# A change to a kernel

A Trainium2 kernel in raw Bass for eight cores. Each change is traced through the code before it is run; then its result is given, and at the end why.

## The inputs

From the reference program:

~~~python
kernel_name = 'mk_decoder_postln_d2_seqx_r8_d0ede3'
~~~

The reference program's inputs, by name, type and shape, before any split over the cores:

~~~text
x: float32 [16, 64, 512]
ctx_4096: float32 [16, 64, 512]
L0_attn_weight_qkv: float32 [6144, 512]
L0_attn_weight_proj: float32 [512, 4096]
L0_xattn_Wq: float32 [512, 512]
L0_xattn_bq: float32 [512]
L0_xattn_Wk: float32 [512, 512]
L0_xattn_bk: float32 [512]
L0_xattn_Wv: float32 [512, 512]
L0_xattn_bv: float32 [512]
L0_xattn_interference: float32 [16, 4, 4]
L0_xattn_amp: float32 [1]
L0_xattn_Wo: float32 [512, 512]
L0_xattn_bo: float32 [512]
L0_ffn_W_base: float32 [512, 512]
L0_ffn_b_base: float32 [512]
L0_ffn_W_router: float32 [8, 512]
L0_ffn_b_router: float32 [8]
L0_ffn_lora_A: float32 [8, 512, 16]
L0_ffn_lora_B: float32 [8, 16, 512]
L1_attn_Wq: float32 [4096, 512]
L1_attn_Wk: float32 [1024, 512]
L1_attn_Wv: float32 [1024, 512]
L1_attn_Wo: float32 [512, 4096]
L1_xattn_Wq: float32 [512, 512]
L1_xattn_bq: float32 [512]
L1_xattn_Wk: float32 [512, 128]
L1_xattn_bk: float32 [128]
L1_xattn_Wv: float32 [512, 128]
L1_xattn_bv: float32 [128]
L1_xattn_Wo: float32 [512, 512]
L1_xattn_bo: float32 [512]
L1_ffn_router_w: float32 [512, 16]
L1_ffn_router_b: float32 [16]
L1_ffn_router_bias: float32 [16]
L1_ffn_ew1: float32 [16, 512, 128]
L1_ffn_eb1: float32 [16, 128]
L1_ffn_ew2: float32 [16, 512, 128]
L1_ffn_eb2: float32 [16, 128]
L1_ffn_ew3: float32 [16, 128, 512]
L1_ffn_eb3: float32 [16, 512]
L1_ffn_sw1: float32 [512, 256]
L1_ffn_sb1: float32 [256]
L1_ffn_sw2: float32 [512, 256]
L1_ffn_sb2: float32 [256]
L1_ffn_sw3: float32 [256, 512]
L1_ffn_sb3: float32 [512]
~~~

## The kernel

This version passes the check below. Parts that the changes do not touch are left out, as marked.

~~~python
from contextlib import ExitStack
import numpy as np
import concourse.bass as bass
from concourse import mybir
F32 = mybir.dt.float32
F32R = mybir.dt.float32r
ALU = mybir.AluOpType
ACT = mybir.ActivationFunctionType
AX = mybir.AxisListType
CORES = 8
P = 128
SEQ_A, SEQ_B, DM = 16, 64, 512
BATCHES = SEQ_A // CORES
KC = DM // P
GROUPS, QPG, HD = 8, 4, 128
# ... lines 16 to 41 left out
class WeightStream:
    def __init__(self, nc, ctx, flat):
        self.nc, self.flat = nc, flat
        self.raw = ctx.enter_context(nc.sbuf_tensor("w_raw", [P, RAW_SLOTS, BLOCK], F32))
        self.w_hi = ctx.enter_context(nc.sbuf_tensor("w_hi", [P, SPLIT_SLOTS, BLOCK], F32R))
        self.w_lo = ctx.enter_context(nc.sbuf_tensor("w_lo", [P, SPLIT_SLOTS, BLOCK], F32R))
# ... lines 48 to 72 left out
    def high(self, act, n):
# ... lines 74 to 77 left out
        self.nc.scalar.copy(self.w_hi[:, m % SPLIT_SLOTS, 0:w], self.raw[:, n % RAW_SLOTS, 0:w]).then_inc(self.hi_done, 1)
# ... lines 79 to 83 left out
    def ready(self, pe, n):
        if n in self.split_at:
            pe.wait_ge(self.lo_done, self.split_at[n] + 1)
        else:
            self.arrived(pe, n)
    def halves(self, n, start, stop):
        s = self.split_at[n] % SPLIT_SLOTS
        return self.w_hi[:, s, start:stop], self.w_lo[:, s, start:stop]
    def columns(self, n, start, stop):
        return self.raw[:, n % RAW_SLOTS, start:stop]
class Core:
    def __init__(self, nc, ctx, d):
        self.nc, self.d = nc, d
        sb = lambda name, shape, dt=F32: ctx.enter_context(nc.sbuf_tensor(name, shape, dt))
        self.stream = WeightStream(nc, ctx, d["weights"])
        self.x = sb("x", [P, DM])
        self.xT = sb("xT", [P, KC, P])
        self.ident = sb("ident", [P, P])
        self.ctx_raw = sb("ctx_raw", [P, KC, P])
        self.bank = ctx.enter_context(nc.psum_tensor("banks", [P, 8, 512], F32))
        self.sem = lambda name: nc.alloc_semaphore(name=name)
        self.norm_semaphores = [self.sem("norm_" + name) for name in Norm.NAMES]
        self.cross_semaphores = [self.sem("cross_" + name) for name in CrossAttention.NAMES]
        self.still = sb("still", [P, P])
        self.still_set = self.sem("still_set")
        self.eps = sb("eps", [P, 1])
# ... lines 110 to 119 stand in the diff
            mm = pe.matmul(out, x[:, k, :], self.stream.columns(blocks[k // per_block], col, col + n),
                           start=start and k == 0, stop=stop and k == KC - 1, skip_group_check=True)
        return mm
    def busy(self, pe, b, n):
        for _ in range(n):
            pe.matmul(self.bank[:, b, 0:P], self.still[:], self.still[:], start=True, stop=True, skip_group_check=True)
    def residual(self, pe, out, start):
# ... lines 127 to 133 stand in the diff
        sb = lambda n, shape: ctx.enter_context(core.nc.sbuf_tensor(f"{name}_{n}", shape, F32))
# ... lines 135 to 143 stand in the diff
        nc.vector.bn_stats(self.stats[:], self.out).then_inc(self.step, 1)
        dve.wait_ge(self.step, self.CHAIN * self.i + 1)
        nc.vector.bn_aggr(self.mv[:], self.stats[:]).then_inc(self.step, 1)
        dve.wait_ge(self.step, self.CHAIN * self.i + 2)
        nc.vector.tensor_scalar(self.neg_half[:], self.mv[:, 1:2], -0.5, -0.5 * EPS, ALU.mult, ALU.add).then_inc(self.step, 1)
        dve.wait_ge(self.dev_done, self.i + 1)
        nc.vector.reciprocal(self.rstd[:], self.dev[:]).then_inc(self.step, 1)
        dve.wait_ge(self.step, self.CHAIN * self.i + 4)
        nc.vector.scalar_tensor_tensor(out=self.newton[:], in0=self.rstd[:], scalar=self.rstd[:, 0:1], in1=self.neg_half[:],
                                       op0=ALU.mult, op1=ALU.mult).then_inc(self.step, 1)
        dve.wait_ge(self.step, self.CHAIN * self.i + 5)
# ... lines 155 to 187 stand in the diff
        self.rows = rows
        self.tensors = {n: ctx.enter_context(core.nc.sbuf_tensor(f"{name}_{n}", [rows.get(n, P), w], F32)) for n, w in widths.items()}
        self.semaphore = core.sem(f"{name}_small_loaded")
        self.loaded = (self.semaphore, 16 * len(widths))
    def load(self, sp):
        for n, to in self.tensors.items():
            src = self.d[n]
            if n not in self.rows and src.shape[0] == 1:
                src = src.broadcast_to([P, src.shape[1]])
            sp.dma_start(to[:], src).then_inc(self.semaphore, 16)
    def __getitem__(self, n):
        return self.tensors[n]
class ColumnAttention:
    def __init__(self, core, ctx):
        self.core, self.nc = core, core.nc
        sb = lambda name, shape, dt=F32, where=ctx: where.enter_context(core.nc.sbuf_tensor(f"l0a_{name}", shape, dt))
# ... lines 204 to 215 left out
        names = ("xq_loaded", "mask_loaded", "keys_loaded", "x_loaded", "q_done", "qT_hi_done", "qT_lo_done", "absorbed",
# ... lines 217 to 219 left out
        (self.xq_loaded, self.mask_loaded, self.keys_loaded, self.x_loaded, self.q_done, self.qT_hi_done, self.qT_lo_done, self.absorbed,
# ... lines 221 to 225 left out
        self.wq, self.wk = {}, {}
        for g in range(GROUPS):
            if g == 0:
                self.wq[g] = [block(DM, (self.q_done, 1)) for _ in range(KC)]
                continue
            first = block(BLOCK, (self.q_done, g + 1))
            if g % 2 == 1:
                self.wk[g // 2] = block(BLOCK, (self.absorbed, KC * (g + 1)), split=True)
            self.wq[g] = [first, block(BLOCK, (self.q_done, g + 1))]
# ... lines 235 to 242 left out
        self.last = (self.out_done, 2 * GROUPS)
    def sync(self, sp):
        core, d = self.core, self.core.d
        sp.dma_start(core.xT[:].rearrange("p k n -> p (k n)"), d["xqT"]).then_inc(self.xq_loaded, 16)
        core.stream.load(sp, self.wq[5][1] + 1)
        for k in range(KC):
            sp.dma_start(self.xkT[:, k, :], d["xkT"][:, k * KEYS:(k + 1) * KEYS]).then_inc(self.keys_loaded, 16)
        sp.dma_start(core.ident[:], d["ident"]).then_inc(core.ident_loaded, 16)
        sp.dma_start(self.mask[:], d["mask0"]).then_inc(self.mask_loaded, 16)
        core.stream.load(sp, self.wq[GROUPS - 1][1] + 1)
# ... lines 253 to 256 left out
    def tensor(self, pe):
        core, bank, stream = self.core, self.core.bank, self.core.stream
        def query(g):
            wait(pe, self.qT_lo_done, g - 1)
            per_block = KC // len(self.wq[g])
            for k in range(KC):
                n = self.wq[g][k // per_block]
                if k % per_block == 0:
                    stream.ready(pe, n)
                for h in range(QPG):
                    col = k % per_block * DM + h * HD
                    mm = pe.matmul(bank[:, g % 2, h * P:(h + 1) * P], stream.columns(n, col, col + HD), core.xT[:, k, :],
                                   start=k == 0 and h == 0, stop=k == KC - 1, skip_group_check=True)
            mm.then_inc(self.q_done, 1)
        def absorb(g):
            pe.wait_ge(self.qT_lo_done, g + 1)
            stream.ready(pe, self.wk[g // 2])
            for c in range(KC):
                wait(pe, (self.qk_even_done, self.qk_odd_done)[c % 2], 2 * (g - 1) + c // 2 + 1)
                col = g % 2 * DM + c * P
                w_hi, w_lo = stream.halves(self.wk[g // 2], col, col + P)
# ... lines 278 to 289 left out
        def turn_scores(q):
# ... lines 291 to 294 left out
            for j in range(2):
                mm = pe.transpose(bank[:, 2 + q % 2, j * P:(j + 1) * P], self.sT[:, q % 2, j, :], core.ident[:])
            mm.then_inc(self.scores_turned, 1)
        def turn_probs(q):
            pe.wait_ge(self.prob_ready, q + 1)
            for j in range(2):
                mm = pe.transpose(bank[:, self.prob_bank(q), j * P:(j + 1) * P],
                                  self.prob[:, q, 4 * j:4 * j + 4, :].rearrange("p a b -> p (a b)"), core.ident[:])
            mm.then_inc(self.prob_turned, 1)
        def average(j):
            if j % 2 == 0:
                pe.wait_ge(self.pbd_front_done, j // 2 + 1)
                pe.wait_ge(self.pbd_back_done, j // 2 + 1)
                stream.ready(pe, self.rows[j // 2])
            for c in (2, 3, 0, 1):
                for r in range(2):
                    b, rows = 4 + 2 * (c // 2) + r, slice(64 * r, 64 * (r + 1))
                    if c % 2 == 0:
                        wait(pe, self.u_back_done if c == 2 else self.u_front_done, 2 * (j - 1) + r + 1)
                    col = j % 2 * DM + c * P
                    mm = pe.matmul(bank[:, b, c % 2 * 2 * P:(c % 2 + 1) * 2 * P], stream.columns(self.rows[j // 2], col, col + P)[rows],
# ... lines 316 to 319 left out
        def values(g):
            wait(pe, self.o_lo_done, g - 1)
            if g % 2 == 0:
                stream.ready(pe, self.wv[g // 2])
            for n, k in enumerate((2, 3, 0, 1)):
                if g == 0 and k % 2 == 0:
                    pe.wait_ge(self.u_back_done if k == 2 else self.u_front_done, 2 * JS)
                col = g % 2 * DM + k * P
                mm = pe.matmul(bank[:, g % 2, :], stream.columns(self.wv[g // 2], col, col + P),
# ... lines 329 to 331 left out
        def output(g):
            pe.wait_ge(self.o_lo_done, g + 1)
            for h in range(QPG):
                if h % 2 == 0:
                    stream.ready(pe, self.wo[g][h // 2])
                w_hi, w_lo = stream.halves(self.wo[g][h // 2], h % 2 * DM, (h % 2 + 1) * DM)
# ... lines 338 to 342 left out
        core.busy(pe, 7, 16)
# ... lines 344 to 375 left out
    def diagonal(self, q, i):
        r = slice(i * PAIR_KEYS, (i + 1) * PAIR_KEYS)
# ... lines 378 to 387 left out
    def next_outputs(self, g):
        blocks = [n for pair in self.wo.values() for n in pair]
        return blocks[2:3] if g == 0 else blocks[2 * g + 1:2 * g + 3]
    def scalar(self, act):
        nc, bank, stream = self.nc, self.core.bank, self.core.stream
        def read_absorbed(g):
            for c in (1, 3):
                act.wait_ge(self.absorbed, KC * g + c + 1)
                nc.scalar.copy(*self.absorbed_keys(g, c)).then_inc(self.qk_odd_done, 1)
        for g in range(GROUPS):
            act.wait_ge(self.q_done, g + 1)
            wait(act, self.absorbed, KC * (g - 1))
            nc.scalar.copy(self.qT_hi[:, g % 2], bank[:, g % 2, :]).then_inc(self.qT_hi_done, 1)
# ... lines 401 to 408 left out
        def read_probs(q):
            act.wait_ge(self.prob_turned, q + 1)
            nc.scalar.copy(*self.diagonal(q, 0))
            nc.scalar.copy(*self.diagonal(q, 1)).then_inc(self.pbd_front_done, 1)
        def read_averages(j):
            for r in range(2):
                act.wait_ge(self.averaged[4 + r], j + 1)
                nc.scalar.copy(*self.averages(j, 0, r)).then_inc(self.u_front_done, 1)
# ... lines 417 to 429 left out
        for g in range(GROUPS):
            act.wait_ge(self.o_done, g + 1)
            wait(act, self.out_done, 2 * (g - 1))
            nc.scalar.copy(*self.by_row(self.oT_hi, g)).then_inc(self.o_hi_done, 1)
# ... lines 434 to 436 left out
        nc, bank, stream = self.nc, self.core.bank, self.core.stream
# ... lines 438 to 452 left out
        nc, bank = self.nc, self.core.bank
# ... lines 454 to 518 left out
class CrossAttention:
    NAMES = ("mix_step", "k_done", "v_done", "q_done", "k_read", "v_read", "q_read", "k_turned",
# ... lines 521 to 524 left out
    def __init__(self, core, ctx, name, mixed, before, small, mix=None):
        self.core, self.nc, self.mixed, self.before, self.small, self.mix = core, core.nc, mixed, before, small, mix
# ... lines 527 to 532 left out
        sb = lambda n, shape, dt=F32: ctx.enter_context(core.nc.sbuf_tensor(f"{name}_{n}", shape, dt))
# ... lines 534 to 549 left out
        (self.mix_step, self.k_done, self.v_done, self.q_done, self.k_read, self.v_read, self.q_read,
# ... lines 551 to 554 left out
        self.once, self.past, self.norm = (1, 0, 0) if mixed else (2, DM // 32 // 2, 3)
# ... lines 556 to 558 left out
        self.wq = [block(BLOCK, (self.q_done, self.once)) for _ in range(2)]
        self.wo = [block(BLOCK, (self.out_done, self.once)) for _ in range(2)]
        self.last = (self.out_done, self.once)
    def unit(self, w, i):
        return w // 2, slice(w // 2 * self.unit_rows, (w // 2 + 1) * self.unit_rows), 2 * (w % 2) + i
    def project_keys(self, pe):
        core = self.core
        pe.wait_ge(core.ctx_loaded, 16)
        core.project(pe, core.bank[:, 0, :], self.wk, DM, source=core.ctx_raw).then_inc(self.k_done, 1)
    def project_values(self, pe, chunks=range(KC)):
        core, bank = self.core, self.core.bank
        mm = core.project(pe, bank[:, 1, 0:self.NV], self.wv, self.NV, source=core.ctx_raw, chunks=chunks)
        if chunks[-1] == KC - 1:
            mm.then_inc(self.v_done, 1)
    def turn_keys(self, pe):
        pe.wait_ge(self.k_read, self.once)
        self.turn(pe, 4, self.k_rows).then_inc(self.k_turned, 1)
    def mix_keys(self, pe):
        bank = self.core.bank
        pe.wait_ge(self.mix_step, 1 + 2 * KC)
        pe.wait_ge(self.kT_done, self.once)
        for c in range(KC):
            mm = pe.matmul(bank[:, 0, c * P:(c + 1) * P], self.mix[:, c, :], self.KT[:, c, :], start=True, stop=True, skip_group_check=True)
        mm.then_inc(self.k_mixed, 1)
    def mix_values(self, pe):
        bank = self.core.bank
        pe.wait_ge(self.vT_done, self.once)
        for c in range(KC):
            mm = pe.matmul(bank[:, 6, c * P:(c + 1) * P], self.VT[:, c, :], self.mix[:, c, :], start=True, stop=True, skip_group_check=True)
        mm.then_inc(self.v_mixed, 1)
    def turn(self, pe, b, rows):
# ... lines 590 to 596 stand in the diff
            wait(pe, self.shifted, self.past + w - 3)
            pe.wait_ge(self.q_ready, self.places + w // 2 + 1)
            for i in range(2):
                place, _, c = self.unit(w, i)
                for b in range(2):
                    mm = pe.matmul(bank[b * SB:(b + 1) * SB, w % 4, i * 4 * SB:(i + 1) * 4 * SB],
                                   self.Qunit[:, c, place, b * SB:(b + 1) * SB], self.Kmask[:, c, :, b * SB:(b + 1) * SB],
                                   start=True, stop=True, skip_group_check=True)
            mm.then_inc(self.scores_done, 1)
        def turn_probs(w):
            pe.wait_ge(self.prob_ready, self.past + w + 1)
            wait(pe, self.probT_ready, self.past + w)
            for i in range(4):
                mm = pe.transpose(pP[:, i * P:(i + 1) * P], self.prob[:, w % 4, 2 * i:2 * i + 2, :].rearrange("p a b -> p (a b)"), core.ident[:])
            mm.then_inc(self.prob_turned, 1)
        def attend(w):
            pe.wait_ge(self.probT_ready, self.past + w + 1)
            if w == 0:
                pe.wait_ge(self.v_masked, self.once)
            for i in range(2):
                _, r, c = self.unit(w, i)
                for b in range(2):
                    for pair in range(2):
                        col = pair * DM + c * P
                        mm = pe.matmul(pO[r, c, b * SB:(b + 1) * SB], self.Vmask[:, b, col + r.start:col + r.stop],
# ... lines 622 to 628 stand in the diff
        pe.wait_ge(self.q_read, self.once)
        self.turn(pe, 4, self.q_rows).then_inc(self.q_turned, 1)
        if self.mixed:
            pe.wait_ge(self.v_read, self.once)
            self.turn(pe, 5, self.v_rows).then_inc(self.v_turned, 1)
            pe.wait_ge(self.qT_done, self.once)
            for c in range(KC):
                mm = pe.matmul(bank[:, 7, c * P:(c + 1) * P], self.mix[:, c, :], self.QT[:, c, :], start=True, stop=True, skip_group_check=True)
            mm.then_inc(self.q_mixed, 1)
        pe.wait_ge(self.k_ready, self.once)
        pe.wait_ge(self.qT_done, self.once)
# ... lines 640 to 643 left out
        for w in range(self.W):
            if w + 3 < self.W:
                scores(w + 3)
            if w == 0:
                core.busy(pe, 5, 12)
# ... lines 649 to 656 left out
        core.project(pe, bank[:, 7, :], self.wo, DM, start=False, source=self.oT).then_inc(self.out_done, 1)
    def scalar_keys_rows(self, act):
        nc, bank = self.nc, self.core.bank
        act.wait_ge(self.k_done, self.once)
        nc.scalar.copy(self.k_rows[:], bank[:, 0, :]).then_inc(self.k_read, 1)
    def scalar_value_rows(self, act):
        nc, bank = self.nc, self.core.bank
        if self.mixed:
            act.wait_ge(self.v_done, self.once)
            nc.scalar.copy(self.v_rows[:], bank[:, 1, :]).then_inc(self.v_read, 1)
    def scalar_keys(self, act):
        nc, bank, stream = self.nc, self.core.bank, self.core.stream
# ... lines 669 to 678 left out
    def scalar_values(self, act):
# ... lines 680 to 682 left out
        for b in range(2):
            for m2 in range(2):
                ins = nc.scalar.copy(*self.masked_v(b, m2))
# ... lines 686 to 697 left out
    def scalar(self, act):
        nc, core, bank, stream = self.nc, self.core, self.core.bank, self.core.stream
        act.wait_ge(self.q_done, self.once)
        nc.scalar.copy(self.q_rows[:], bank[:, 2, :]).then_inc(self.q_read, 1)
# ... lines 702 to 704 left out
        def read_probT(w):
            act.wait_ge(self.prob_turned, self.past + w + 1)
            wait(act, self.av_done, self.past + w - 1)
            nc.scalar.copy(self.probT[:, w % 2].rearrange("p i n -> p (i n)"), bank[:, 4, :]).then_inc(self.probT_ready, 1)
# ... lines 709 to 718 left out
        nc.scalar.copy(self.oT[:].rearrange("p c n -> p (c n)"), bank[:, 6, :]).then_inc(self.o_done, 1)
    def vector_context(self, dve):
        nc, bank = self.nc, self.core.bank
# ... lines 722 to 727 left out
    def build_mix(self, dve):
        nc, core = self.nc, self.core
        dve.wait_ge(*self.small.loaded)
        if self.mixed:
            nc.vector.tensor_scalar(self.inter, self.inter, self.amp[:, 0:1], 0.1, ALU.mult, ALU.mult).then_inc(self.mix_step, 1)
            dve.wait_ge(self.mix_step, 1)
            for c in range(KC):
# ... lines 735 to 737 left out
                nc.vector.tensor_tensor(self.mix[:, c, :], self.mix[:, c, :], core.ident[:], ALU.add).then_inc(self.mix_step, 1)
# ... lines 739 to 741 left out
    def vector(self, dve):
        nc, core, bank = self.nc, self.core, self.core.bank
# ... lines 744 to 756 left out
        def soften(ahead, behind):
            if ahead is not None:
# ... lines 759 to 761 left out
            if behind is not None:
                dve.wait_ge(self.exp_done, self.past + behind + 1)
                nc.vector.tensor_reduce(self.total[:, behind % 4], self.prob[:, behind % 4], AX.X, ALU.add).then_inc(self.total_done, 1)
            if ahead is not None:
# ... lines 766 to 769 left out
            if behind is not None:
# ... lines 771 to 775 left out
    def gpsimd(self, pool, norm_before):
        nc, core, stream = self.nc, self.core, self.core.stream
# ... lines 778 to 780 left out
        pool.wait_ge(*norm_before.rows_turned)
# ... lines 782 to 786 left out
class LowRankExperts:
    def __init__(self, core, ctx, name, before, small):
        self.core, self.nc, self.before, self.small = core, core.nc, before, small
        sb = lambda n, shape, dt=F32: ctx.enter_context(core.nc.sbuf_tensor(f"{name}_{n}", shape, dt))
        sem = lambda n: core.sem(f"{name}_{n}")
        self.base_bias, self.router_bias, self.inv_k = small["base_bias"], small["router_bias"], small["inv_k"]
        self.z, self.top, self.run, self.weight = [sb(n, [P, E0]) for n in ("z", "top", "run", "weight")]
        self.tau = sb("tau", [P, 1])
        self.hw, self.hwT = sb("hw", [P, P]), sb("hwT", [P, P])
        names = ("x_biased", "low_rank_done", "step", "hw_done", "hw_turned", "hwT_done", "base_done", "out_done")
        (self.x_biased, self.low_rank_done, self.step, self.hw_done, self.hw_turned, self.hwT_done,
         self.base_done, self.out_done) = map(sem, names)
        block = core.stream.block
        self.w_low = [block(BLOCK, (self.low_rank_done, 1))]
# ... lines 801 to 809 stand in the diff
        pe.wait_ge(self.hw_done, 1)
        pe.transpose(bank[:, 1, 0:P], self.hw[:], core.ident[:]).then_inc(self.hw_turned, 1)
        pe.wait_ge(self.hwT_done, 1)
        stream.ready(pe, self.w_up)
        pe.matmul(bank[:, 7, :], self.hwT[:], stream.columns(self.w_up, 0, DM), start=False, stop=True,
                  skip_group_check=True).then_inc(self.out_done, 1)
    def scalar(self, act):
        nc, bank = self.nc, self.core.bank
        act.wait_ge(self.hw_turned, 1)
        nc.scalar.copy(self.hwT[:], bank[:, 1, 0:P]).then_inc(self.hwT_done, 1)
    def vector(self, dve):
        nc, bank = self.nc, self.core.bank
# ... lines 822 to 825 left out
        dve.wait_ge(self.low_rank_done, 1)
# ... lines 827 to 837 left out
    def gpsimd(self, pool, norm_before):
        nc, core = self.nc, self.core
        pool.wait_ge(*self.small.loaded)
        pool.wait_ge(*norm_before.rows_turned)
        nc.gpsimd.tensor_tensor(core.x[:], core.x[:], self.base_bias[:], ALU.add).then_inc(self.x_biased, 1)
class RowAttention:
    NQK = (QPG + 1) * P
    def __init__(self, core, ctx, before, small):
        self.core, self.nc, self.before, self.small = core, core.nc, before, small
        sb = lambda name, shape, dt=F32: ctx.enter_context(core.nc.sbuf_tensor(f"l1a_{name}", shape, dt))
# ... lines 848 to 859 left out
         self.exp_done, self.total_done, self.inv_done, self.prob_ready, self.prob_turned, self.probT_done, self.av_done,
         self.o_hi_done, self.o_lo_done, self.out_done) = map(sem, names)
        block = core.stream.block
        self.wq, self.wkv, self.wo = {}, {}, {}
        for g in range(GROUPS + 3):
            if g < GROUPS:
                self.wq[g] = [block(BLOCK, (self.proj_done, g + 1)) for _ in range(2)]
                self.wkv[g] = block(BLOCK, (self.proj_done, g + 1))
            if g >= 3:
                self.wo[g - 3] = [block(BLOCK, (self.out_done, 2 * (g - 3) + h + 1), split=True) for h in range(2)]
        self.last = (self.out_done, 2 * GROUPS)
# ... lines 871 to 877 stand in the diff
            if g != 1:
# ... lines 879 to 884 stand in the diff
                    col = k % 2 * DM + h * HD
                    pe.matmul(to[:, h * P:(h + 1) * P], stream.columns(self.wq[g][k // 2], col, col + HD), core.xT[:, k, :],
                              start=k == 0 and h == 0, stop=k == KC - 1, skip_group_check=True)
            stream.ready(pe, self.wkv[g])
            for k in range(KC):
                col = k * 2 * HD
                pe.matmul(to[:, n - P:n], stream.columns(self.wkv[g], col, col + HD), core.xT[:, k, :],
                          start=k == 0, stop=k == KC - 1, skip_group_check=True)
                mm = pe.matmul(to[:, n:n + HD], core.xT[:, k, :], stream.columns(self.wkv[g], col + HD, col + 2 * HD),
                               start=False, stop=k == KC - 1, skip_group_check=True)
            mm.then_inc(self.proj_done, 1)
# ... lines 896 to 907 left out
        def turn_probs(g):
            pe.wait_ge(self.prob_ready, g + 1)
            wait(pe, self.probT_done, g)
            for j in range(2):
                mm = pe.transpose(bank[:, 5, j * P:(j + 1) * P], self.prob[:, g % 2, 2 * j:2 * j + 2, :].rearrange("p a b -> p (a b)"),
                                  core.ident[:])
            mm.then_inc(self.prob_turned, 1)
        def attend(g):
# ... lines 916 to 918 left out
            for b in range(2):
                for odd in range(2):
                    rows = slice(odd * SB, (odd + 1) * SB)
# ... lines 922 to 926 left out
        def output(g, halves=range(2)):
            pe.wait_ge(self.o_lo_done, g + 1)
            for half in halves:
                stream.ready(pe, self.wo[g][half])
                for h in (2 * half, 2 * half + 1):
                    w_hi, w_lo = stream.halves(self.wo[g][half], h % 2 * DM, (h % 2 + 1) * DM)
# ... lines 933 to 935 left out
        project(0)
        project(1)
        pe.wait_ge(self.mask_rounded, 1)
        for g in range(GROUPS):
            scores(g)
            if g + 2 < GROUPS:
                project(g + 2)
            elif g + 2 == GROUPS:
                pe.wait_ge(self.rope_read, GROUPS)
                pe.wait_ge(self.v_done, GROUPS)
                cross.project_keys(pe)
# ... lines 947 to 950 left out
            if g == GROUPS - 1:
                output(g - 1, [1])
                cross.project_values(pe)
# ... lines 954 to 956 left out
            if g == GROUPS - 1:
                cross.turn_keys(pe)
            attend(g)
        core.busy(pe, 6, 5)
        output(GROUPS - 1)
    def scalar(self, act, cross):
        nc, bank, stream = self.nc, self.core.bank, self.core.stream
        def read_v(g):
# ... lines 965 to 967 left out
            nc.scalar.copy(self.v[:, g % 3, 0, :], v)
            nc.scalar.copy(self.v[0:SB, g % 3, 1, :], v[SB:P])
            nc.scalar.copy(self.v[SB:P, g % 3, 1, :], v[0:SB]).then_inc(self.v_done, 1)
        def read_attended(g):
            act.wait_ge(self.av_done, 2 * (g + 1))
            wait(act, self.out_done, 2 * (g - 1))
            nc.scalar.copy(*self.attended(self.oT_hi, g)).then_inc(self.o_hi_done, 1)
        act.wait_ge(*self.small.loaded)
        nc.scalar.copy(self.mask_r[:], self.small["mask"][:])
        nc.scalar.copy(self.ident_r[:], self.core.ident[:]).then_inc(self.mask_rounded, 1)
        read_v(0)
        read_v(1)
        for g in range(GROUPS):
# ... lines 981 to 986 left out
            if g == GROUPS - 2:
                cross.scalar_keys_rows(act)
            act.wait_ge(self.prob_turned, g + 1)
            wait(act, self.av_done, 2 * (g - 1))
            nc.scalar.copy(self.probT[:, g % 2].rearrange("p j n -> p (j n)"), bank[:, 5, 0:2 * P]).then_inc(self.probT_done, 1)
# ... lines 992 to 996 left out
    def vector(self, dve, cross):
        nc, bank, stream = self.nc, self.core.bank, self.core.stream
# ... lines 999 to 1047 left out
class RoutedExperts:
    STEPS = 1 + E1 // QUAD
    def __init__(self, core, ctx, name, before, small):
        self.core, self.nc, self.before, self.small = core, core.nc, before, small
        sb = lambda n, shape, dt=F32: ctx.enter_context(core.nc.sbuf_tensor(f"{name}_{n}", shape, dt))
# ... lines 1053 to 1061 left out
        names = ("x_biased", "r_done", "step", "exp_done", "gate_turned", "gateT_read", "h_done", "a1_done", "a2_done",
                 "silu_done", "hid_done", "h_turned", "hT_done", "y_done")
        (self.x_biased, self.r_done, self.step, self.exp_done, self.gate_turned, self.gateT_read, self.h_done,
         self.a1_done, self.a2_done, self.silu_done, self.hid_done, self.h_turned, self.hT_done, self.y_done) = map(sem, names)
        block = core.stream.block
        self.wr = [block(KC * P, (self.r_done, 1))]
        self.w12, self.w3 = {}, {}
        for s in range(self.STEPS + 2):
            if s < self.STEPS:
                self.w12[s] = [block(BLOCK, (self.h_done, 2 * s + 1 + (i // 2 if s else 1))) for i in range(2 if s == 0 else 4)]
            if s >= 2:
                self.w3[s - 2] = [block(BLOCK, (self.y_done, s - 1)) for _ in range(1 if s == 2 else 2)]
        self.last = (self.y_done, self.STEPS)
# ... lines 1075 to 1081 stand in the diff
            wait(pe, self.a2_done, s - 1)
            if s == 0:
                core.project(pe, bank[:, 0, :], self.w12[0], DM).then_inc(self.h_done, 2)
            else:
                core.project(pe, bank[:, s % 2, :], self.w12[s][0:2], DM).then_inc(self.h_done, 1)
                core.project(pe, bank[:, 2 + s % 2, :], self.w12[s][2:4], DM).then_inc(self.h_done, 1)
        def turn_hidden(s):
            pe.wait_ge(self.hid_done, s + 1)
            wait(pe, self.hT_done, s - 1)
            for e in range(self.columns(s)[1] // P):
                mm = pe.transpose(bank[:, 4 + s % 2, e * P:(e + 1) * P], self.hid[:, s % 2, e * P:(e + 1) * P], core.ident[:])
            mm.then_inc(self.h_turned, 1)
        def output(s):
            pe.wait_ge(self.hT_done, s + 1)
            n = self.columns(s)[1] // P
            for e in range(n):
                if e % 2 == 0:
                    stream.ready(pe, self.w3[s][e // 2])
                mm = pe.matmul(bank[:, 7, :], self.hT[:, s % 2, e * P:(e + 1) * P],
# ... lines 1101 to 1107 stand in the diff
        for s in range(self.STEPS):
            if s + 2 < self.STEPS:
                hidden(s + 2)
            if s + 1 < self.STEPS:
                turn_hidden(s + 1)
            if s == 0:
                pe.wait_ge(self.x_biased, 1)
                core.residual(pe, bank[:, 7, :], True)
                pe.wait_ge(self.step, self.GATE_STEPS)
                pe.transpose(bank[0:E1, 6, P:2 * P], self.gate[:], core.ident[:]).then_inc(self.gate_turned, 1)
            output(s)
            if s == 0:
                pe.wait_ge(self.gateT_read, 1)
                pe.matmul(bank[:, 7, :], self.gateT[:], self.b3[:], start=False, stop=False, skip_group_check=True)
    def scalar(self, act):
        nc, bank = self.nc, self.core.bank
        act.wait_ge(self.step, 3)
        nc.scalar.activation(self.score[:], self.score[:], ACT.Exp).then_inc(self.exp_done, 1)
        for s in range(self.STEPS):
# ... lines 1127 to 1131 left out
            nc.scalar.copy(self.hT[:, s % 2, 0:n], bank[:, 4 + s % 2, 0:n]).then_inc(self.hT_done, 1)
            if s == 1:
                act.wait_ge(self.gate_turned, 1)
                nc.scalar.copy(self.gateT[:], bank[0:E1, 6, P:2 * P]).then_inc(self.gateT_read, 1)
    def vector(self, dve):
        nc, bank = self.nc, self.core.bank
# ... lines 1138 to 1150 left out
        def biased(s):
            col, n = self.columns(s)
# ... lines 1153 to 1155 left out
            nc.vector.tensor_tensor(self.a1[:, s % 2, 0:n], h1, self.b1[:, col], ALU.add).then_inc(self.a1_done, 1)
            nc.vector.tensor_tensor(self.a2[:, s % 2, 0:n], h2, self.b2[:, col], ALU.add).then_inc(self.a2_done, 1)
        def product(s):
# ... lines 1159 to 1165 left out
            for e in range(QUAD):
                h, expert = slice(e * P, (e + 1) * P), QUAD * (s - 1) + e
# ... lines 1168 to 1173 left out
        dve.wait_ge(self.r_done, 1)
# ... lines 1175 to 1196 left out
            product(s)
    def gpsimd(self, pool, norm_before):
        nc, core = self.nc, self.core
        pool.wait_ge(*self.small.loaded)
        pool.wait_ge(*norm_before.rows_turned)
        nc.gpsimd.tensor_tensor(core.x[:], core.x[:], self.sb3[:], ALU.add).then_inc(self.x_biased, 1)
def build(nc, d, out):
    with ExitStack() as ctx:
        core = Core(nc, ctx, d)
        cross_widths = {"biases": 3 * KC, "row_mask": 4, "bo": DM}
        small_x0 = Constants(core, ctx, "x0", {**cross_widths, "unit_mask": 4, "inter": KC * 4, "amp": 1, "same": 32})
# ... lines 1208 to 1214 stand in the diff
        small_f1 = Constants(core, ctx, "f1", {"b1": 2 * P + E1 * P, "b2": 2 * P + E1 * P, "b3": DM, "sb3": DM, "r_bias": E1,
# ... lines 1216 to 1234 stand in the diff
            @block.sync
            def _(sp):
                attn0.sync(sp)
                small_x0.load(sp)
                stream.load(sp, attn0.wo[GROUPS - 1][1] + 1 + RAW_SLOTS)
                sp.wait_ge(*attn0.last)
                small_f0.load(sp)
                small_a1.load(sp)
                stream.load(sp, attn1.wkv[3] + 1)
                small_x1.load(sp)
                stream.load(sp, cross1.wo[1] + 1)
                small_f1.load(sp)
                stream.load(sp, len(stream.widths))
                sp.wait_ge(*norm_f1.rows_done)
                sp.dma_start(out, core.x[:]).then_inc(stored, 16)
                sp.wait_ge(stored, 16)
            @block.tensor
            def _(pe):
# ... lines 1253 to 1283 stand in the diff
                norm_a0.root(act, ACT.Exp)
                cross0.scalar_keys_rows(act)
                norm_a0.front(act)
                cross0.scalar_value_rows(act)
                cross0.scalar(act)
                norm_x0.root(act)
                norm_x0.front(act)
                ffn0.scalar(act)
                norm_f0.root(act, ACT.Exp)
                norm_f0.front(act)
                attn1.scalar(act, cross1)
                norm_a1.root(act, ACT.Exp)
                norm_a1.front(act)
                cross1.scalar_keys(act)
                cross1.scalar_values(act)
                cross1.scalar(act)
                norm_x1.root(act, ACT.Exp)
                norm_x1.front(act)
                ffn1.scalar(act)
                norm_f1.root(act)
            @block.vector
            def _(dve):
                attn0.vector_queries(dve)
                attn0.vector_softmax(dve)
                cross0.build_mix(dve)
                attn0.vector_values(dve)
                norm_a0.rows(dve)
                norm_a0.back(dve)
                cross0.vector_context(dve)
                cross0.vector(dve)
                norm_x0.rows(dve)
                norm_x0.back(dve)
                ffn0.vector(dve)
                norm_f0.rows(dve)
                norm_f0.back(dve)
                attn1.vector(dve, cross1)
                cross1.vector_context(dve)
                norm_a1.rows(dve)
                norm_a1.back(dve)
                cross1.vector(dve)
                norm_x1.rows(dve)
                norm_x1.back(dve)
                ffn1.vector(dve)
                norm_f1.rows(dve)
            @block.gpsimd
            def _(pool):
                attn0.gpsimd(pool)
                cross0.gpsimd(pool, norm_a0)
                ffn0.gpsimd(pool, norm_x0)
                attn1.gpsimd(pool)
                cross1.gpsimd(pool, norm_a1)
                ffn1.gpsimd(pool, norm_x1)
# ... lines 1336 to 1346 left out
def _weight_blocks(n):
    blocks = []
    w = n["L0_attn_weight_qkv"].reshape(GROUPS, QPG + 2, HD, DM)
    for g in range(GROUPS):
        if g == 0:
            blocks += np.split(w[g, 0:QPG].reshape(DM, DM).T, KC)
            continue
        queries = _halves(w[g, 0:QPG].reshape(DM, DM).T)
        blocks += [queries[0], side(w[g - 1, QPG], w[g, QPG]), queries[1]] if g % 2 else queries
    keys = n["x"].transpose(1, 0, 2).reshape(KEYS // P, P, DM)
    blocks += [side(keys[j], keys[j + 1]) for j in range(0, JS, 2)]
    for g in range(GROUPS):
        if g % 2 == 0:
            blocks.append(side(_k_major(w[g, QPG + 1].T), _k_major(w[g + 1, QPG + 1].T)))
        if g > 0:
            blocks += out_blocks(n["L0_attn_weight_proj"], g - 1)
    blocks += out_blocks(n["L0_attn_weight_proj"], GROUPS - 1)
    return blocks + _later_blocks(n)
def _later_blocks(n):
    blocks = []
    for name in ("Wk", "Wv", "Wq", "Wo"):
        blocks += _halves(n["L0_xattn_" + name].T)
    f = "L0_ffn_"
    low, router = n[f + "lora_A"].transpose(1, 0, 2).reshape(DM, P), np.repeat(n[f + "W_router"].T, R0, axis=1)
    blocks.append(_k_major(side(low, router)))
    blocks += _halves(n[f + "W_base"].T)
    blocks.append(n[f + "lora_B"].reshape(P, DM))
    for g in range(GROUPS + 3):
        if g < GROUPS:
            blocks += _halves(n["L1_attn_Wq"][DM * g:DM * (g + 1)].T)
            blocks.append(_k_major(side(n["L1_attn_Wk"][HD * g:HD * (g + 1)].T, n["L1_attn_Wv"][HD * g:HD * (g + 1)].T)))
        if g >= 3:
            blocks += out_blocks(n["L1_attn_Wo"], g - 3)
    blocks += _halves(_share(n["L1_xattn_Wk"]))
    blocks.append(_k_major(n["L1_xattn_Wv"]))
    blocks += _halves(n["L1_xattn_Wq"]) + _halves(n["L1_xattn_Wo"])
    f = "L1_ffn_"
    blocks.append(_k_major(np.repeat(n[f + "router_w"], P // E1, axis=1)))
    steps = 1 + E1 // QUAD
    for s in range(steps + 2):
        if s == 0:
            blocks += _halves(side(n[f + "sw1"], n[f + "sw2"]))
        elif s < steps:
            quad = slice(QUAD * (s - 1), QUAD * s)
            blocks += _halves(side(*n[f + "ew1"][quad])) + _halves(side(*n[f + "ew2"][quad]))
        if s == 2:
            blocks.append(side(n[f + "sw3"][:P], n[f + "sw3"][P:]))
        elif s > 2:
            e = n[f + "ew3"][QUAD * (s - 3):QUAD * (s - 2)]
            blocks += [side(e[0], e[1]), side(e[2], e[3])]
    return blocks
def _share(w):
    return np.repeat(w.reshape(-1, 8, 1, 16), 4, axis=2).reshape(-1, DM)
def _constants():
# ... lines 1401 to 1412 left out
    return {
        "ident": np.eye(P, dtype=np.float32),
# ... lines 1415 to 1430 left out
def _lay_out(inputs):
# ... lines 1432 to 1452 left out
    for c in range(CORES):
        mine = slice(BATCHES * c, BATCHES * (c + 1))
# ... lines 1455 to 1474 left out
~~~

## The check

Each version is built for the chip and then run in the instruction-level simulator with its race detector on. The run must end, and the outputs must be finite and agree with the reference within bounds. A version can fail by a data race, a semaphore race, a deadlock, NaN or inf, wrong values, a read of memory that it has not written, or a refusal by the build. The simulator fills memory that was never written with NaN and refuses most reads of bytes that still belong to an earlier tile. The race detector takes semaphore waits and drains, with what follows from them, as order. Queue order serves between TensorE's matmuls and transposes, except in the row-tile case below; on another engine it does not order a compute instruction's write after an earlier compute instruction's read, whatever the distance. It also counts as data races, when nothing orders them, two engines on one PSUM bank and 32-partition quadrant, reads included; two matmuls from different row tiles of one tiling mode into one bank and quadrant; and two Pool instructions in which different Q7 cores both read or both write the same 16 partitions, the cores being counted from each operand's start partition. A wait on an engine's compute instruction covers its earlier compute instructions. Most reads of SBUF or PSUM bytes last written under another tensor's name are refused, padding included.

## Change 1, to the kernel above

~~~diff
--- before.py
+++ after.py
@@ -110,10 +110,12 @@
         self.eps_set = self.sem("eps_set")
         self.ident_loaded = self.sem("ident_loaded")
         self.ctx_loaded = self.sem("ctx_loaded")
-    def project(self, pe, out, blocks, n, start=True, stop=True, source=None, chunks=range(KC)):
+    def project(self, pe, out, blocks, n, start=True, stop=True, source=None, chunks=range(KC), norm=None):
         x = self.xT if source is None else source
         per_block = KC // len(blocks)
         for k in chunks:
+            if norm is not None:
+                norm.ready(pe, k)
             if k % per_block == 0:
                 self.stream.ready(pe, blocks[k // per_block])
             col = k % per_block * n
@@ -127,7 +129,6 @@
         return pe.matmul(out, self.ident[:], self.x[:], start=start, stop=False, skip_group_check=True)
 class Norm:
     CHAIN = 6
-    HALF = DM // 2
     NAMES = ("step", "dev_done", "normed", "turned", "x_front_done", "x_back_done")
     def __init__(self, core, ctx, name, i, out_bank, turn_banks, out_done):
         self.core, self.nc, self.i = core, core.nc, i
@@ -135,9 +136,9 @@
         self.stats, self.mv = sb("stats", [P, 6]), sb("mv", [P, 2])
         self.neg_half, self.dev, self.rstd, self.newton, self.unused = [sb(n, [P, 1]) for n in ("neg_half", "dev", "rstd", "newton", "unused")]
         self.step, self.dev_done, self.normed, self.turned, self.x_front_done, self.x_back_done = core.norm_semaphores
-        self.out, self.turn_banks = core.bank[:, out_bank, :], [core.bank[:, b, 0:self.HALF] for b in turn_banks]
+        self.out, self.turn_banks = core.bank[:, out_bank, :], [core.bank[:, b, 0:P] for b in turn_banks]
         self.out_done = out_done
-        self.rows_done, self.rows_turned = [(a, 2 * (i + 1)) for a in (self.normed, self.turned)]
+        self.rows_done, self.rows_turned = [(a, KC * (i + 1)) for a in (self.normed, self.turned)]
     def rows(self, dve):
         nc, x = self.nc, self.core.x
         dve.wait_ge(*self.out_done)
@@ -155,33 +156,34 @@
         nc.vector.scalar_tensor_tensor(out=self.rstd[:], in0=self.newton[:], scalar=1.5, in1=self.rstd[:],
                                        op0=ALU.add, op1=ALU.mult).then_inc(self.step, 1)
         dve.wait_ge(self.step, self.CHAIN * self.i + 6)
-        for h in range(2):
-            half = slice(h * self.HALF, (h + 1) * self.HALF)
-            nc.vector.tensor_scalar(x[:, half], self.out[:, half], self.mv[:, 0:1], self.rstd[:, 0:1],
+        for k in range(KC):
+            part = slice(k * P, (k + 1) * P)
+            nc.vector.tensor_scalar(x[:, part], self.out[:, part], self.mv[:, 0:1], self.rstd[:, 0:1],
                                     ALU.subtract, ALU.mult).then_inc(self.normed, 1)
     def root(self, act, after=None):
         act.wait_ge(self.step, self.CHAIN * self.i + 2)
         self.nc.scalar.activation(self.dev[:], self.mv[:, 1:2], ACT.Sqrt, bias=self.core.eps[:]).then_inc(self.dev_done, 1)
         if after is not None:
             self.nc.scalar.activation(self.unused[:], self.mv[:, 1:2], after)
-    def halves(self, xT, h):
-        return xT[:, h * KC // 2:(h + 1) * KC // 2, :].rearrange("p k n -> p (k n)")
-    def turn(self, pe):
-        for h in range(2):
-            pe.wait_ge(self.normed, 2 * self.i + h + 1)
-            for k in range(KC // 2):
-                col = h * self.HALF + k * P
-                mm = pe.transpose(self.turn_banks[h][:, k * P:(k + 1) * P], self.core.x[:, col:col + P], self.core.ident[:])
-            mm.then_inc(self.turned, 1)
+    def turn(self, pe, chunks):
+        self.n_turned = chunks[-1] + 1
+        for k in chunks:
+            pe.wait_ge(self.normed, KC * self.i + k + 1)
+            pe.transpose(self.turn_banks[k], self.core.x[:, k * P:(k + 1) * P], self.core.ident[:]).then_inc(self.turned, 1)
     def front(self, act):
-        act.wait_ge(self.turned, 2 * self.i + 1)
-        self.nc.scalar.copy(self.halves(self.core.xT, 0), self.turn_banks[0]).then_inc(self.x_front_done, 1)
+        for k in range(KC - 1):
+            act.wait_ge(self.turned, KC * self.i + k + 1)
+            self.nc.scalar.copy(self.core.xT[:, k, :], self.turn_banks[k]).then_inc(self.x_front_done, 1)
     def back(self, dve):
-        dve.wait_ge(self.turned, 2 * self.i + 2)
-        self.nc.vector.tensor_copy(self.halves(self.core.xT, 1), self.turn_banks[1]).then_inc(self.x_back_done, 1)
-    def ready(self, pe):
-        pe.wait_ge(self.x_front_done, self.i + 1)
-        pe.wait_ge(self.x_back_done, self.i + 1)
+        dve.wait_ge(self.turned, KC * (self.i + 1))
+        self.nc.vector.tensor_copy(self.core.xT[:, KC - 1, :], self.turn_banks[KC - 1]).then_inc(self.x_back_done, 1)
+    def ready(self, pe, k):
+        if k == 1 and self.n_turned < KC:
+            self.turn(pe, (2, 3))
+        if k < KC - 1:
+            pe.wait_ge(self.x_front_done, (KC - 1) * self.i + k + 1)
+        else:
+            pe.wait_ge(self.x_back_done, self.i + 1)
 class Constants:
     def __init__(self, core, ctx, name, widths, rows={}):
         self.d = {n: core.d[f"{name}_{n}"] for n in widths}
@@ -590,7 +592,7 @@
         for c in range(KC):
             mm = pe.transpose(self.core.bank[:, b, c * P:(c + 1) * P], rows[:, c * P:(c + 1) * P], self.core.ident[:])
         return mm
-    def tensor(self, pe):
+    def tensor(self, pe, norm):
         core, bank = self.core, self.core.bank
         pP, pO = bank[:, 4, :], bank[:, 6, :].rearrange("p (c n) -> p c n", c=KC)
         def scores(w):
@@ -622,7 +624,7 @@
                                        self.probT[:, w % 2, 2 * i + pair, b * SB:(b + 1) * SB],
                                        start=pair == 0, stop=pair == 1, skip_group_check=True, tile_position=(0, r.start))
             mm.then_inc(self.av_done, 1)
-        core.project(pe, bank[:, 2, :], self.wq, DM).then_inc(self.q_done, 1)
+        core.project(pe, bank[:, 2, :], self.wq, DM, norm=norm).then_inc(self.q_done, 1)
         if self.mixed:
             self.mix_keys(pe)
         pe.wait_ge(self.kT_done, self.once)
@@ -801,9 +803,9 @@
         self.w_base = [block(BLOCK, (self.base_done, 1)) for _ in range(2)]
         self.w_up = block(DM, (self.out_done, 1))
         self.last = (self.out_done, 1)
-    def tensor(self, pe):
+    def tensor(self, pe, norm):
         core, bank, stream = self.core, self.core.bank, self.core.stream
-        core.project(pe, bank[:, 0, 0:2 * P], self.w_low, 2 * P).then_inc(self.low_rank_done, 1)
+        core.project(pe, bank[:, 0, 0:2 * P], self.w_low, 2 * P, norm=norm).then_inc(self.low_rank_done, 1)
         core.project(pe, bank[:, 7, :], self.w_base, DM, stop=False).then_inc(self.base_done, 1)
         pe.wait_ge(self.x_biased, 1)
         core.residual(pe, bank[:, 7, :], False)
@@ -871,7 +873,7 @@
     def projected(self, g):
         b = 2 if g == 1 else 0
         return self.core.bank[:, b:b + 2, :].rearrange("p a n -> p (a n)")
-    def tensor(self, pe, cross):
+    def tensor(self, pe, cross, norm):
         core, bank, stream = self.core, self.core.bank, self.core.stream
         def project(g):
             to, n = self.projected(g), self.NQK
@@ -879,6 +881,8 @@
                 wait(pe, self.rope_read, g)
                 wait(pe, self.v_done, g)
             for k in range(KC):
+                if g == 0:
+                    norm.ready(pe, k)
                 if k % 2 == 0:
                     stream.ready(pe, self.wq[g][k // 2])
                 for h in range(QPG):
@@ -1075,7 +1079,7 @@
         self.GATE_STEPS = 22
     def columns(self, s):
         return (slice(0, 2 * P), 2 * P) if s == 0 else (slice(2 * P + (s - 1) * DM, 2 * P + s * DM), DM)
-    def tensor(self, pe):
+    def tensor(self, pe, norm):
         core, bank, stream = self.core, self.core.bank, self.core.stream
         def hidden(s):
             wait(pe, self.a1_done, s - 1)
@@ -1101,7 +1105,7 @@
                                stream.columns(self.w3[s][e // 2], e % 2 * DM, (e % 2 + 1) * DM),
                                start=False, stop=s == self.STEPS - 1 and e == n - 1, skip_group_check=True)
             mm.then_inc(self.y_done, 1)
-        core.project(pe, bank[:, 6, 0:P], self.wr, P).then_inc(self.r_done, 1)
+        core.project(pe, bank[:, 6, 0:P], self.wr, P, norm=norm).then_inc(self.r_done, 1)
         hidden(0)
         hidden(1)
         turn_hidden(0)
@@ -1208,7 +1212,7 @@
         mix = ctx.enter_context(nc.sbuf_tensor("x0_mix", [P, KC, P], F32))
         with ExitStack() as c0:
             attn0 = ColumnAttention(core, c0)
-        norm_a0 = Norm(core, ctx, "norm_a0", 0, 2, (3, 5), attn0.last)
+        norm_a0 = Norm(core, ctx, "norm_a0", 0, 2, (3, 5, 6, 7), attn0.last)
         small_f0 = Constants(core, ctx, "f0", {"base_bias": DM, "router_bias": E0, "inv_k": E0})
         small_a1 = Constants(core, ctx, "l1a", {"mask": SB, "cos": SB, "sin": SB})
         small_x1 = Constants(core, ctx, "x1", {**cross_widths, "unit_mask": 2, "v_bias": P})
@@ -1216,19 +1220,19 @@
                                                "s_bias": E1, "before": E1 * E1}, rows={"b3": E1})
         with ExitStack() as c1:
             cross0 = CrossAttention(core, c1, "x0", True, attn0.last, small_x0, mix)
-        norm_x0 = Norm(core, ctx, "norm_x0", 1, 7, (5, 6), cross0.last)
+        norm_x0 = Norm(core, ctx, "norm_x0", 1, 7, (3, 4, 5, 6), cross0.last)
         with ExitStack() as c2:
             ffn0 = LowRankExperts(core, c2, "f0", cross0.last, small_f0)
-        norm_f0 = Norm(core, ctx, "norm_f0", 2, 7, (2, 3), ffn0.last)
+        norm_f0 = Norm(core, ctx, "norm_f0", 2, 7, (4, 5, 6, 2), ffn0.last)
         with ExitStack() as c3:
             attn1 = RowAttention(core, c3, ffn0.last, small_a1)
             with ExitStack() as c4:
                 cross1 = CrossAttention(core, c4, "x1", False, (attn1.proj_done, GROUPS), small_x1)
-        norm_a1 = Norm(core, ctx, "norm_a1", 3, 7, (3, 5), attn1.last)
-        norm_x1 = Norm(core, ctx, "norm_x1", 4, 7, (5, 6), cross1.last)
+        norm_a1 = Norm(core, ctx, "norm_a1", 3, 7, (3, 5, 6, 0), attn1.last)
+        norm_x1 = Norm(core, ctx, "norm_x1", 4, 7, (2, 3, 4, 5), cross1.last)
         with ExitStack() as c5:
             ffn1 = RoutedExperts(core, c5, "f1", cross1.last, small_f1)
-        norm_f1 = Norm(core, ctx, "norm_f1", 5, 7, (2, 3), ffn1.last)
+        norm_f1 = Norm(core, ctx, "norm_f1", 5, 7, (2, 3, 4, 5), ffn1.last)
         stored = core.sem("stored")
         stream = core.stream
         with nc.Block() as block:
@@ -1253,31 +1257,23 @@
                 attn0.tensor(pe)
                 cross0.project_keys(pe)
                 cross0.project_values(pe, range(KC // 2))
-                norm_a0.turn(pe)
+                norm_a0.turn(pe, (0, 1))
                 cross0.project_values(pe, range(KC // 2, KC))
                 cross0.turn_keys(pe)
-                norm_a0.ready(pe)
-                cross0.tensor(pe)
-                core.busy(pe, 0, 11)
-                norm_x0.turn(pe)
-                core.busy(pe, 0, 3)
-                norm_x0.ready(pe)
-                ffn0.tensor(pe)
-                core.busy(pe, 4, 11)
-                norm_f0.turn(pe)
-                core.busy(pe, 4, 3)
-                norm_f0.ready(pe)
-                attn1.tensor(pe, cross1)
-                core.busy(pe, 2, 11)
-                norm_a1.turn(pe)
-                core.busy(pe, 2, 3)
-                norm_a1.ready(pe)
-                cross1.tensor(pe)
-                core.busy(pe, 0, 11)
-                norm_x1.turn(pe)
-                core.busy(pe, 0, 3)
-                norm_x1.ready(pe)
-                ffn1.tensor(pe)
+                norm_a0.turn(pe, (2, 3))
+                cross0.tensor(pe, norm_a0)
+                core.busy(pe, 0, 9)
+                norm_x0.turn(pe, (0, 1))
+                ffn0.tensor(pe, norm_x0)
+                core.busy(pe, 1, 9)
+                norm_f0.turn(pe, (0, 1))
+                attn1.tensor(pe, cross1, norm_f0)
+                core.busy(pe, 2, 9)
+                norm_a1.turn(pe, (0, 1))
+                cross1.tensor(pe, norm_a1)
+                core.busy(pe, 0, 9)
+                norm_x1.turn(pe, (0, 1))
+                ffn1.tensor(pe, norm_x1)
             @block.scalar
             def _(act):
                 attn0.scalar(act)
~~~

### Trace

1. The hunks in order.
 - `project` gains `norm=None` and calls `norm.ready(pe, k)` per chunk.
 - `Norm` drops `HALF`. `turn_banks` becomes four [P, P] slices, and `rows_done`/`rows_turned` become KC*(i+1).
 - `rows` writes x in four parts, each incrementing `normed`.
 - `turn(pe, chunks)` transposes each chunk into its own bank and sets `n_turned`.
 - `front` copies chunks 0..2 on ScalarE, `back` copies chunk 3 on VectorE, and `ready(pe, k)` may issue `turn(pe, (2, 3))`.
 - The four `tensor` methods pass `norm`.
 - Bank lists change for all six norms, and the PE block is reordered with new `busy` banks and counts.

2. Semaphore counts. `normed` gains 4 per norm; `turn` waits for 4i+k+1. For i=0: 1,2,3,4; for i=3: 13..16. `turned` gains 4 per norm; `front` waits 4i+1..4i+3 and `back` waits 4(i+1). `x_front_done` gains 3 per norm, and `ready` waits 3i+k+1 for k=0..2: i=0 gives 1,2,3, i=4 gives 13,14,15. `x_back_done` gains 1 and waits i+1. norm_f1 has only `rows` and `root`; `rows_done` = (normed, 24) and five earlier norms give 20, so 24 is reached. Each semaphore has one incrementing engine: `normed` and `x_back_done` VectorE, `turned` PE, `x_front_done` ScalarE. The counts agree.

3. Does `n_turned` make `ready` issue the second turn once only? For norm_a0, `turn((0,1))` sets 2, then `turn((2,3))` sets 4, so at k=1 `4 < 4` is false. For norm_x0, the PE block sets 2; in `project`, k=0 waits x_front_done for chunk 0, its matmuls are issued, then k=1 turns 2 and 3 and waits for chunk 1. At k=2, `n_turned` is 4. This is Python state fixed at build, and each norm has its own object. In RowAttention the call is guarded by `g == 0`, once per k.

4. Can that placement deadlock? The k=1 turn waits `normed` 4i+3 and 4i+4, which VectorE produces in `rows` before `back`. ScalarE's `front` waits `turned` for chunks 0 and 1, already issued, then for chunk 2, which PE issues before needing x_front_done for chunk 2. `back` waits turned 4(i+1), issued before PE waits x_back_done. For norm_a0 the PE order is keys, half values, turn 0-1, half values, `turn_keys` (waits `k_read`), turn 2-3. ScalarE's order is `root`, `scalar_keys_rows`, `front`, `scalar_value_rows`: k_read precedes front, so front's wait for chunk 2 comes after the wait PE needs. `v_read` follows front and is needed only in `cross0.tensor`. No cycle arises.

5. Who last used the turn banks of norm_a0, (3, 5, 6, 7)? Its output bank is 2. ColumnAttention averages use banks 4..7 (`b = 4 + 2*(c//2) + r`), whose readers finish before `values`: g==0 waits `u_back_done` and `u_front_done` at 2*JS. So 6 and 7 were drained before the end. Banks g%2 (0, 1) hold values and queries. `mix_values` writes bank 6 and the mixed query writes bank 7 inside `cross0.tensor`. Are chunk 2's bank 6 and chunk 3's bank 7 read by then? `project` waits x_front_done for chunk 2 and x_back_done for chunk 3 before the query finishes, and `mix_keys`, `mix_values` and the q_mixed matmul come after. Bank 5, holding chunk 1, is written by `turn(pe, 5, v_rows)` after those waits. That closes. Bank 4 belongs to turned keys. Whether ColumnAttention's `output` or V-turn code uses bank 3, 6 or 7 late stands in left-out lines 338 to 342 and 434 to 452.

6. norm_x0, banks (3, 4, 5, 6), out bank 7. Cross attention uses 0..3 for scores by w%4, 4 for probabilities, 5 for busy, 6 for pO. Scores in bank 3 are read by VectorE or ScalarE in soften/exp; prob_ready follows, and attend waits probT_ready. The turn waits `normed`, which follows `out_done`, which follows o_done, which follows ScalarE's read of bank 6 and all probT reads of bank 4. Every score bank's reader precedes prob_ready, hence probT_ready. `core.busy(pe, 0, 9)` after output matmuls writes bank 0, whose last scores were read likewise. Then `ffn0` writes bank 0 [0:2P] and later bank 1 and 7. Bank 1 is not a turn bank. Bank 7 is norm's own output: `w_base` overwrites bank 7 after x has been read by k=3 waits, and `rows` reads of bank 7 completed before normed. For both cross attentions this ordering is the same.

7. norm_f0, banks (4, 5, 6, 2), `busy(pe, 1, 9)`. ffn0 uses 0 (low rank), 1 (transpose of hw), 7. Bank 1's reader, ScalarE `hwT_done`, is waited by PE before the last matmul, so busy in 1 is ordered. Banks 4..6 and 2 were last read in cross0 or norm_x0's copies, all waited. Then attn1's `project(0)` writes `projected(0)` = banks 0:2, n = 640 columns, plus HD: 768. Each q slice h lies in 0..511 of bank 0. Chunk 3 in bank 2 must be read before `project(1)` writes banks 2 and 3: `project(0)` at k=3 waited x_back_done = 3. Closed. Bank 0 and 1 are not turn banks, and the interleaved transposes at k=1 land in 5's neighbours 6 and 2, so the open accumulation in bank 0 is untouched: the Trainium skill's PSUM page confines a clear to the whole bank of the output.

8. The interleaved accumulation elsewhere. cross query in bank 2 opens at k=0; turn of chunks 2, 3 at k=1 must avoid bank 2. norm_a1 banks (3, 5, 6, 0): chunks 2, 3 go to 6 and 0. Safe for the bank-2 group. norm_x1 (2, 3, 4, 5) with ffn1 router in bank 6: chunks in 4, 5. Safe. norm_x0 with ffn0 in bank 0: chunks in 5, 6. Safe.

9. norm_a1 in detail: banks 3, 5, 6, 0 while cross1's keys sit in bank 0 and values in bank 1, keys turned in bank 4, during attn1. Bank 0 [keys rows] is read by ScalarE `scalar_keys_rows` giving `k_read`, and `turn_keys` waits k_read before `attend(7)`. So chunk 3 into bank 0 at k=1 follows that read. Bank 1 values stay unread until `scalar_values`, and no turn touches bank 1. `busy(pe, 2, 9)`: bank 2 was busy's bank before as well, with its write placed at the same point. Bank 6 had `core.busy(pe, 6, 5)` before `output(7)`, from PE itself; attended readers gave o_lo_done, waited. Bank 5 was read by probT_done before attend. Bank 3: scores location is in left-out lines, but the scores must be read before prob_ready.

10. Does anything write bank 0 while VectorE's `back` reads it? In cross1, scores(0) writes bank 0 after `k_ready` and `qT_done`, and after project's x_back_done wait. ScalarE's `scalar_keys` comes after `front`; it reads bank 4. VectorE `vector_context` for cross1 runs before norm_a1.rows and reads values or keys in bank 1 or 4 in left-out lines; a read of bank 1 collides with no turn. Bank 4 is not in norm_a1's list.

11. norm_x1 banks (2, 3, 4, 5): scores banks 2, 3, probabilities 4, busy 5; drained as in step 6. ffn1's `hidden(0)` writes 0, `hidden(1)` writes 1 and 3, `turn_hidden` writes 4, all after project(wr) waited for k=3. `busy(pe, 0, 9)` is PE order before hidden(0).

12. Is xT overwritten while PE reads it? `front` writes chunk 0 while the previous users' matmuls must be complete. normed depends on out_done, whose PE increment follows all earlier PE matmuls. VectorE writing x against PE transposes or `residual`: residual precedes out_done, and x parts k versus chunk transposes are disjoint columns. gpsimd's addition to x waits `rows_turned` = 4(i+1), set after all four transposes. In norm_a0, xT's earlier readers (queries) are long complete.
 The early gap: at k=0 PE reads xT chunk 0 while ScalarE writes chunks 1, 2: disjoint bytes.

13. PSUM collisions between ScalarE and VectorE: each chunk has its own bank, and `rows` reads 7 (2 for a0) while front reads others. a0's out bank 2 is written by the query project after x_front_done for chunk 0 only. At k=0 the query matmul into bank 2 starts with chunk 0's ready: PE waited x_front_done 1, not `normed` 4 from that wait. But `turn((2,3))` in the PE stream already waited normed 3 and 4 before `cross0.tensor`, so VectorE's reads of bank 2 are finished. For the others the first project goes to bank 0, 0, 2 and 6, while rows reads bank 7; no sharing. `rows` part 3 overlaps transposes in (3,4), (4,5), (3,5), (2,3): never 7.

14. Weighing. Counts, banks and order close in the printed lines. The riskiest new access is the query matmul into bank 2 for norm_a0 beside VectorE's row reads, closed by `norm_a0.turn(pe, (2, 3))` before `cross0.tensor`. The remaining risk lies in left-out readers of banks 3, 6, 7 in the first attention and of bank 0 before norm_a1. The forecast is a pass.

Verdict before the run: it passes the check (chance of passing: 82 in 100).

### Result

The version passed the check. It also gave the right result on a Trainium2 chip.

## Why change 1 passed

A near version failed with a data race:

~~~text
PsumBankConflict: PSUM bank conflict (core 0): PE WRITE(banks) and the earlier DVE READ(banks) both use PSUM bank 2, partitions 0-31, and nothing orders them: the earlier instruction is DVE instruction #116 and engine PE is only synchronized with DVE instructions through #114.
[cut]
~~~

From that version to this one:

~~~diff
--- before.py
+++ after.py
@@ -166,5 +166,6 @@
         if after is not None:
             self.nc.scalar.activation(self.unused[:], self.mv[:, 1:2], after)
-    def turn(self, pe, chunks=range(KC)):
+    def turn(self, pe, chunks):
+        self.n_turned = chunks[-1] + 1
         for k in chunks:
             pe.wait_ge(self.normed, KC * self.i + k + 1)
@@ -178,5 +179,5 @@
         self.nc.vector.tensor_copy(self.core.xT[:, KC - 1, :], self.turn_banks[KC - 1]).then_inc(self.x_back_done, 1)
     def ready(self, pe, k):
-        if k == 1:
+        if k == 1 and self.n_turned < KC:
             self.turn(pe, (2, 3))
         if k < KC - 1:
@@ -1260,4 +1261,5 @@
                 cross0.project_values(pe, range(KC // 2, KC))
                 cross0.turn_keys(pe)
+                norm_a0.turn(pe, (2, 3))
                 cross0.tensor(pe, norm_a0)
                 core.busy(pe, 0, 9)
~~~

The easiest place to break is PSUM bank 2 at the first norm. `norm_a0 = Norm(core, ctx, "norm_a0", 0, 2, (3, 5, 6, 7), attn0.last)` puts the norm's input in bank 2, where `rows` reads it with `bn_stats` and then in four `tensor_scalar` instructions, one per chunk. The query product goes to the same bank: `core.project(pe, bank[:, 2, :], self.wq, DM, norm=norm)`.

With per-chunk waits, the k=0 matmul needs only `x_front_done` 1, which reaches back to the first part of `rows`. What orders it after the third and fourth reads is `norm_a0.turn(pe, (2, 3))` before `cross0.tensor(pe, norm_a0)`: its waits are `normed` 3 and 4. The guard `self.n_turned < KC` keeps `ready` from turning those chunks again.

The near version had no such early turn; its `ready` turned chunks 2 and 3 at k=1, after the k=0 matmul into bank 2. The message reports a PE write and a DVE read in bank 2, with PE synchronized only through DVE #114 while the read is #116. That fits the fourth part, two instructions past the second, whose `normed` 2 PE had awaited; the identification is likely.

The deciding rule, in the check's text and the Trainium skill's PSUM page, is that two engines on one bank and 32-partition quadrant must be ordered, whatever the columns. The other norms read bank 7, while the product opened first goes to another bank.

The trace in hindsight. The forecast was right. Step 13 decided it: it saw that the k=0 matmul into bank 2 is covered by the early turn's waits on `normed` 3 and 4.

Step 9's claim that bank 1 stays unread until `scalar_values` and step 10's "it reads bank 4" are unsupported: the bodies of `vector_context` and `scalar_keys` are left out, and step 10 itself allows `vector_context` to read bank 1.

Steps 5, 9, 10 and 14 leaned on left-out readers of banks 0, 1, 3, 4, 6 and 7; the pass shows no conflict there in the simulator.

To carry over. When a wait for a whole result is split into waits per chunk, check for each matmul issued after the first chunk whether its PSUM bank is still read for later chunks. Count which increment the engine has awaited by then.
